# A change to a kernel

A Trainium2 kernel in raw Bass. Each change is traced through the code before it is run; then its result is given, and at the end why.

## The inputs

The reference program's inputs, by name, type and shape:

~~~text
L0_attn_x: float32 [4, 512, 256]
L0_attn_W_K: float32 [16, 128, 256]
L0_attn_W_Q: float32 [16, 128, 256]
L0_attn_W_V: float32 [16, 128, 256]
L0_attn_W_O: float32 [256, 2048]
L0_ffn_down_w: float32 [256, 128]
L0_ffn_down_b: float32 [128]
L0_ffn_up_w: float32 [128, 256]
L0_ffn_up_b: float32 [256]
L0_ffn_router_w: float32 [256, 8]
L0_ffn_router_b: float32 [8]
L0_ffn_shared_w1: float32 [128, 128]
L0_ffn_shared_b1: float32 [128]
L0_ffn_shared_w2: float32 [128, 128]
L0_ffn_shared_b2: float32 [128]
L0_ffn_core_w: float32 [256, 256]
L0_ffn_core_b: float32 [256]
L0_ffn_e0_w1: float32 [128, 128]
L0_ffn_e0_b1: float32 [128]
L0_ffn_e0_w2: float32 [128, 128]
L0_ffn_e0_b2: float32 [128]
L0_ffn_e1_w1: float32 [128, 256]
L0_ffn_e1_b1: float32 [256]
L0_ffn_e1_w2: float32 [256, 128]
L0_ffn_e1_b2: float32 [128]
L0_ffn_e2_w1: float32 [128, 384]
L0_ffn_e2_b1: float32 [384]
L0_ffn_e2_w2: float32 [384, 128]
L0_ffn_e2_b2: float32 [128]
L0_ffn_e3_w1: float32 [128, 512]
L0_ffn_e3_b1: float32 [512]
L0_ffn_e3_w2: float32 [512, 128]
L0_ffn_e3_b2: float32 [128]
L0_ffn_e4_w1: float32 [128, 128]
L0_ffn_e4_b1: float32 [128]
L0_ffn_e4_w2: float32 [128, 128]
L0_ffn_e4_b2: float32 [128]
L0_ffn_e5_w1: float32 [128, 256]
L0_ffn_e5_b1: float32 [256]
L0_ffn_e5_w2: float32 [256, 128]
L0_ffn_e5_b2: float32 [128]
L0_ffn_e6_w1: float32 [128, 384]
L0_ffn_e6_b1: float32 [384]
L0_ffn_e6_w2: float32 [384, 128]
L0_ffn_e6_b2: float32 [128]
L0_ffn_e7_w1: float32 [128, 512]
L0_ffn_e7_b1: float32 [512]
L0_ffn_e7_w2: float32 [512, 128]
L0_ffn_e7_b2: float32 [128]
L0_c: float32 [4, 256]
L0_wmod: float32 [256, 1536]
~~~

## The kernel

This version passes the check below. Parts that the changes do not touch are left out, as marked.

~~~python
from contextlib import ExitStack
import concourse.bass as bass
from concourse import mybir
F32 = mybir.dt.float32
F32R = mybir.dt.float32r
U32 = mybir.dt.uint32
ALU = mybir.AluOpType
ACT = mybir.ActivationFunctionType
AX = mybir.AxisListType
B, S, D, H, DH = 4, 512, 256, 16, 128
NU = B * H
NG = 4
HID = [128, 256, 384, 512, 128, 256, 384, 512]
NC = sum(HID) // 128
EXPERT = [e for e, h in enumerate(HID) for _ in range(h // 128)]
LAG = 3
EULER = 2.718281828459045
WARM = 60, 16, 12
INV = 1.0 / float(DH) ** 0.5
BIG = 3.0e38
F_W1, F_DOWN, F_CORE, F_SH1, F_SH2, F_UP, F_RT = 0, 2560, 2816, 3328, 3456, 3584, 3840
F_END = 3856
W2_END = NC * 128
C_ID, C_MASK, C_EXM, C_IOTA, C_COST, C_RB, C_ONE, C_END = 0, 128, 640, 800, 808, 816, 824, 832
B_DOWN, B_SH1, B_B1, B_SH2, B_END = 0, 1, 2, 22, 23
P_OFF = [0, 128, 384, 768]
S_AT = [(1, 0), (2, 256), (1, 128), (0, 0)]
S_ORDER = [(1, [0, 2]), (0, [3]), (2, [1])]
T_BLK = [(0, 4), (4, 3), (8, 2), (7, 1)]
def unit(u):
    return u // 16, (u % 16) // 4, u % 4
def attention_plan():
    pre, post = {}, {}
    fill = {}
    def put(where, i, *events):
        where.setdefault(i, []).extend(events)
    put(post, 0, ("ms",))
    for b in (1, 2, 3):
        i = (0, 2, 5)[b - 1]
        if b == 1:
            put(pre, i, ("h", b, 0))
            put(post, i, ("h", b, 1))
            continue
        fill[i] = [[("st", b, 0)], [("st", b, 1)], [("st", b, 2)], [("st", b, 3)]]
        fill[i + 1] = [[("nm", b, 0)], [("nm", b, 1)]]
        put(post, i + 1, ("h", b, 0))
        put(post, i + 2, ("h", b, 1))
    for n in range(4, 16):
        put(pre, 16 * (n // 4 - 1) + 5 + 2 * (n % 4), ("wh", n))
    for n in range(16, 20):
        put(pre, 34 + n, ("wh", n))
    for b in range(2):
        fill[54 + 4 * b] = [[("st", B + b, k)] for k in range(4)]
        fill[55 + 4 * b] = [[("nm", B + b, 0)], [("nm", B + b, 1)]]
        put(post, 55 + 4 * b, ("h2", b, 0))
        put(post, 56 + 4 * b, ("h2", b, 1))
        put(post, 57 + 4 * b, ("r", b))
    fill[58] = [[("rs", 0, 1), ("rs", 0, 2)]] + fill[58]
    put(post, 58, *[("rp", 0, c) for c in range(4)])
    fill[59] += [[], [("rs", 0, 3)], [("rs", 0, 4)]]
    fill[60] = [[("rs", 0, k)] for k in range(5, 10)]
    fill[61] = [[("rs", 0, k)] for k in range(10, 15)]
    put(post, 61, ("wt", 0))
    fill[62] = [[("st", 6, 0), ("st", 6, 1)], [("st", 6, 2)], [("st", 6, 3)], [("nm", 6, 0), ("nm", 6, 1)]]
    put(post, 61, ("wh", 20), ("ld", 22))
    plan = [("mod0",)] + [("st", 0, k) for k in range(4)] + [
        ("silu",), ("nb", 0), ("nm", 0, 0), ("nm", 0, 1), ("mod",), ("wh", 0), ("ld", 2),
        ("h", 0, 0), ("h", 0, 1), ("wh", 1), ("ld", 3),
        ("q", 0), ("st", 1, 0), ("st", 1, 1), ("k", 0), ("wh", 2), ("ld", 4), ("S", 0), ("st", 1, 2), ("st", 1, 3),
        ("q", 1), ("ri", 0), ("k", 1), ("norm", 0), ("nb", 1), ("ty", 0), ("nm", 1, 0), ("nm", 1, 1), ("v", 0, 0),
        ("mg",), ("tr", 0), ("S", 1), ("q", 2), ("ri", 1), ("k", 2), ("norm", 1), ("ty", 1), ("pt", 0), ("mh",), ("v", 0, 1),
        ("wh", 3), ("tr", 1)]
    loads = {0: [5]}
    for i, events in pre.items():
        for ev in events:
            if ev[0] == "wh":
                loads.setdefault(i + 1, []).append(ev[1] + 2)
    for i in range(NU):
        steps = list(fill.get(i, []))
        def add(*events):
            for ev in events:
                plan.append(ev)
                if steps and ev[0] in ("S", "q", "wo", "z", "v"):
                    plan.extend(steps.pop(0))
        if i + 2 < NU:
            add(("S", i + 2))
        if i + 3 < NU:
            add(("q", i + 3))
        if i + 2 < NU:
            add(("ri", i + 2))
        if i + 3 < NU:
            add(("k", i + 3))
        if i + 2 < NU:
            add(("norm", i + 2))
        if i >= 2:
            add(("wo", i // 2 - 1, i % 2))
        if i + 2 < NU:
            add(("ty", i + 2), ("v", i // 2 + 1, i % 2))
        if i + 1 < NU:
            add(("pt", i + 1))
        add(*pre.get(i, []))
        add(("z", i))
        if i + 2 < NU:
            add(("tr", i + 2))
        plan += [("ld", n) for n in loads.get(i, [])]
        plan += [ev for group in steps for ev in group]
        plan += post.get(i, [])
        if i + 2 == NU:
            plan += [("dn", 0), ("b1",)]
    return plan
def ffn_plan():
    last = NU // 2 - 1
    at = {}
    def put(t, j, *events):
        at.setdefault((t, j), []).extend(events)
    put(0, 0, ("wh", 21))
    put(0, 0, ("rs", 1, 1))
    put(0, 1, ("rs", 1, 2), ("wo", last, 0))
    put(0, 2, ("wo", last, 1), ("wl", 0), ("wl", 1))
    put(0, 3, ("wh", 22))
    for k in range(3):
        put(0, 2 + k, ("d0", k))
    put(0, 4, ("h2", 2, 0))
    put(0, 5, ("h2", 2, 1), ("wl", 2), ("wl", 3))
    for k, j in enumerate((6, 7, 8, 9)):
        put(0, j, ("st", 7, k))
    for c in range(3):
        put(0, 9 + c, ("dta", c))
    put(0, 12, ("dt",), ("nm", 7, 0))
    put(0, 14, ("nm", 7, 1))
    put(0, 16, ("h2", 3, 0))
    put(0, 16, ("hs", 0, 0))
# ... lines 133 to 138 left out
        def at_(i, *events):
            put(*divmod(i, NC + 1), *events)
# ... lines 141 to 176 left out
def EXP_OF(n):
    t, j = divmod(n, NC + 1)
    return t, (0 if j == 0 else 1 + EXPERT[j - 1])
MISC = {"h": True, "q": True, "k": True, "v": True, "z": True, "wo": False, "h2": True, "r": False,
        "dn": True, "up": False, "wt": False, "D": False, "mg": False, "ms": False, "dt": False}
BY_V = (0, 1, 21, 22)
ACT_NM = ((0, 1), (1, 0), (1, 1))
OWN = [("acc", B - 1, 8)]
def build(nc, x, ct, wmod, wat, wfa, wfb, cst, bcol, b2, ub, cb, out, scr, scw):
    plan = attention_plan() + ffn_plan()
    use, rd = {}, {}
    for ev in plan:
        if ev[0] in MISC:
# ... lines 190 to 200 left out
    for ev in plan:
        if ev[0] in ("h", "h2"):
            wo_before[ev] = sum(1 for w in plan[:plan.index(ev)] if w[0] == "wo")
    with ExitStack() as ctx:
        def sb(name, cols, dt=F32, parts=128):
            return ctx.enter_context(nc.sbuf_tensor(name, [parts, cols], dt))
        def sem(name):
            return ctx.enter_context(nc.semaphore(name))
        hh, hl = sb("hh", 4096, F32R), sb("hl", 4096, F32R)
        W = [sb("W0", 8192, F32R), sb("W1", 8192, F32R)]
        X = sb("X", 4096)
# ... lines 212 to 215 left out
        gab = sb("gab", 1024 + 1280)
        bc = sb("bc", B_END)
        rows = sb("rows", 128 + 1024, parts=8)
        oub = sb("oub", 256)
        modt = sb("modt", 32)
        sil = sb("sil", 24)
        mv = sb("mv", 8 + 24)
        rs = sb("rs", 16)
        sm = sb("sm", 4)
        nb = sb("nb", 4)
        ri = sb("ri", 4)
# ... lines 227 to 234 left out
        with ExitStack() as att:
            def sa(name, cols, dt=F32):
                return att.enter_context(nc.sbuf_tensor(name, [128, cols], dt))
            qk = sa("qk", 2048, F32R)
            PB = sa("PB", 1280)
# ... lines 240 to 249 left out
        PS = [ctx.enter_context(nc.psum_tensor(f"S{n}", [128, 512], F32)) for n in range(3)]
        PT = [ctx.enter_context(nc.psum_tensor(f"T{n}", [128, 512], F32)) for n in range(2)]
        M = [ctx.enter_context(nc.psum_tensor(f"M{n}", [128, 512], F32)) for n in range(3)]
# ... lines 253 to 257 left out
        s_ct, s_wm, s_wm2, s_c, s_b, s_bc, s_g, s_gb = (sem(n) for n in ("s_ct", "s_wm", "s_wm2", "s_c", "s_b", "s_bc", "s_g", "s_gb"))
        s_st = [sem("s_st0"), sem("s_st1")]
        s_wh, s_wl, s_wd, s_w1 = sem("s_wh"), sem("s_wl"), sem("s_wd"), sem("s_w1")
        s_sil, s_mod, s_mc, s_gr, s_gd = (sem(n) for n in ("s_sil", "s_mod", "s_mc", "s_gr", "s_gd"))
        mf, mh, me = sem("mf"), sem("mh"), sem("me")
# ... lines 263 to 265 left out
        s_v, s_a, s_mh = sem("s_v"), sem("s_a"), sem("s_mh")
# ... lines 267 to 269 left out
        s_y, s_hs, s_xg, s_xl = (sem(n) for n in ("s_y", "s_hs", "s_xg", "s_xl"))
# ... lines 271 to 279 left out
        s_fin, s_out = sem("s_fin"), sem("s_out")
        def bank(ev):
            return M[use[ev] % 3]
        def hi_done(eng, n):
            eng.wait_ge(s_w1, 1) if n == 1 else eng.wait_ge(s_wh, n + (n == 0))
        def lo_done(eng, n):
            if n in BY_V:
                eng.wait_ge(s_wd, 1 + BY_V.index(n))
            else:
                eng.wait_ge(s_wl, n - 1)
        def hT(b, k):
            s = slice(b * 1024 + k * 512, b * 1024 + k * 512 + 512)
            return hh[:, s], hl[:, s]
        def hTc(b, k, c):
            s = slice(b * 1024 + k * 512 + c * 128, b * 1024 + k * 512 + c * 128 + 128)
            return hh[:, s], hl[:, s]
        def wt(slot, at, n):
            return W[slot][:, at:at + n], W[slot][:, 4096 + at:4096 + at + n]
        def z_half(u, c2):
            e = u % 2
            return 2 * e + c2 if u // 2 % 2 == 0 else e + 2 * c2
        def zs(u):
            n, m = z_half(u, 0), z_half(u, 1)
            both = zt[:].rearrange("p (s a n) -> p s a n", s=4, a=2)[:, n:m + 1:m - n]
            return both[:, :, 0], both[:, :, 1]
        def zc(u, c2, c):
            o = z_half(u, c2) * 512 + 128 * c
            return zt[:, o:o + 128], zt[:, o + 256:o + 384]
        def P_blocks(i, j0, n):
            a = P_OFF[i] + 128 * j0
            return PB[:, a:a + 128 * n].rearrange("p (j s c) -> p j c s", s=32, c=4)
        def Y_blocks(k, n):
            return Yt.rearrange("p (c k r) -> p k c r", c=4, k=10)[:, k:k + 3 * n - 2:3]
        def pt_block(t, j):
            k, n = T_BLK[j]
            return t[:].rearrange("p (b k r) -> p k b r", b=4, k=10)[:, k:k + n]
        def u_at(t):
            o = (t % 2) * 1024
            return ur[:, o:o + 512], ur[:, o + 512:o + 1024]
        def gx_at(t, k):
            o = (t % 2) * 1024 + k * 512
            return gxh[:, o:o + 512], gxl[:, o:o + 512]
        def acc_at(t):
            return stage[:, 1024 + (t % 2) * 512:1536 + (t % 2) * 512]
        def Gs(n):
            o = (n % 4) * 1024
            return Gr[:, o:o + 512], Gr[:, o + 512:o + 1024]
        def wb_at(i):
            o = (i % 2) * 512
            return (gab if i % 4 < 2 else tmp)[:, o:o + 512]
        def wT(t):
            return rows[0:8, 128 + (t % 2) * 512:640 + (t % 2) * 512]
        def xn_at(ev):
            return stage[:, 0:1024] if ev[:2] == ("h2", 3) else tmp[:]
        def lane(pair, a, n):
            return pair[0][:, a:a + n], pair[1][:, a:a + n]
        def piece(n):
            if n < 16:
                return wat[n // 4][:, (n % 4) * 1024:(n % 4) * 1024 + 1024], (n // 4) % 2, (n % 4) * 1024, 1024
            if n < 20:
                a = (n - 16) * 1024
                w = min(1024, F_END - a)
                return wfa[:, a:a + w], 0, a, w
            a = (n - 20) * 1024
            w = min(1024, W2_END - a)
            return wfb[:, a:a + w], 1, a, w
        def piece_after(n):
            if n < 8:
                return None
            if n < 20:
                return ("wo", 8 * (n // 4) - 9, 1)
            return ("v", NU // 2 - 1, 1)
# ... lines 352 to 354 left out
        def _(sp):
            def load(n):
                src, _, _, w = piece(n)
                sp.dma_start(stage[:, (n % 2) * 1024:(n % 2) * 1024 + w], src).then_inc(s_st[n % 2], 16)
            def load_x(b):
                sp.dma_start(X[:, b * 1024:b * 1024 + 1024], x[:, b * 1024:b * 1024 + 1024]).then_inc(s_x[b], 16)
            for n, done in enumerate((s_x[0], s_xh)):
                sp.dma_start(X[:, 512 * n:512 * n + 512], x[:, 512 * n:512 * n + 512]).then_inc(done, 16)
            sp.dma_start(cc[:, 0:128], cst[:, 0:128]).then_inc(s_id, 16)
            sp.dma_start(PB[:, 0:1024], wmod[:, 0:1024]).then_inc(s_wm, 16)
            load(0)
            load(1)
            sp.dma_start(cc[:, 128:], cst[:, 128:]).then_inc(s_c, 16)
            load_x(1)
            sp.dma_start(X[:, 2048:4096], wmod[:, 1024:3072]).then_inc(s_wm2, 16)
            for ev in plan:
                if ev[0] == "ms":
                    sp.wait_ge(mf, use[ev] + 1)
                    load_x(2)
                    load_x(3)
                elif ev[0] == "ld":
                    n = ev[1]
                    lo_done(sp, n - 2)
                    load(n)
                elif ev[0] == "wt":
                    t = ev[1]
                    sp.wait_ge(me, use[ev] + 1)
                    sp.dma_start(scw[8 * t:8 * t + 8, :], wT(t)).then_inc(s_ws[t], 16)
                elif ev[0] == "wl":
                    i = ev[1]
                    sp.wait_ge(s_ws[i // 8], 16)
                    if i < 2:
                        sp.wait_ge(me, use[("wo", NU // 2 - 1, 1)] + 1)
                    elif i < 4:
                        sp.wait_ge(mf, use[("h2", 2, 1)] + 1)
                    else:
                        sp.wait_ge(s_ac, acc_no[divmod(i - 4, 8)[0], (i - 4) % 8 + 1] + 1)
                    sp.dma_start(wb_at(i), scw[i:i + 1, :].broadcast_to([128, 512])).then_inc(s_wb[i % 4], 16)
                elif ev[0] == "tr":
                    u = ev[1]
                    sp.wait_ge(s_ty, u + 1)
                    if u >= 2:
                        sp.wait_ge(mf, use[("z", u - 2)] + 1)
                    for b in range(4):
                        src = Yt[32 * b:32 * b + 32, :].rearrange("p (c n) -> p c n", c=4)
                        sp.dma_start(ptl[u % 2][:, 320 * b:320 * b + 320].bitcast(F32), src).then_inc(s_pt[u % 2], 16)
                elif ev == ("z", NU - 1):
                    sp.wait_ge(s_gd, 32)
                    sp.wait_ge(s_pt[1], 64 * (NU // 2))
                    flat = scr[1].rearrange("(o b) n -> o (b n)", o=1)
                    sp.dma_start(gab[:, 1024:2048], flat.broadcast_to([128, 1024])).then_inc(s_gb, 16)
                elif ev[0] == "up" and (ev[2] == 1 or ev[1] == B - 1):
                    _, t, c = ev
                    sp.wait_ge(s_fin, 2 * t + c + 1)
                    s = slice(t * 1024 + 512 * c * (t == B - 1), t * 1024 + 512 * (c + 1))
                    sp.dma_start(out[:, s], X[:, s]).then_inc(s_out, 16)
            sp.wait_ge(s_out, 16 * (B + 1))
        @block.gpsimd
        def _(pool):
            pool.memset(rs[:, 12:16], -0.5).then_inc(s_mh, 1)
            pool.memset(ebase[:], float(EULER)).then_inc(s_mh, 1)
            pool.dma_start(bc[:], bcol).then_inc(s_bc, 16)
            pool.dma_start(rows[:, 0:128], b2).then_inc(s_b, 16)
            pool.dma_start(oub[:], ub.broadcast_to([128, 256])).then_inc(s_b, 16)
            pool.dma_start(gab[:, 0:256], cb.broadcast_to([128, 256])).then_inc(s_b, 16)
            ln_no = 0
            for ev in plan:
                if ev[0] == "st" and ev[2] == 3:
                    if ln_no == 0:
                        pool.wait_ge(s_mh, 2)
                    pool.wait_ge(s_ve, ln_no + 1)
                    pool.tensor_tensor(rs[:, 4:8], rs[:, 0:4], rs[:, 12:16], ALU.pow).then_inc(s_r0, 1)
                    ln_no += 1
                if ev[0] == "mg":
                    rg, g1, g2 = rows[0:4, 640:1152], gab[0:4, 0:512], gab[0:4, 512:1024]
                    pool.wait_ge(s_ob, 2)
                    pool.wait_ge(me, use[ev] + 1)
                    pool.tensor_scalar(g2, rg, 0.0, 0.5, ALU.is_ge, ALU.subtract).then_inc(s_gr, 1)
                    pool.wait_ge(s_gr, 1)
                    pool.tensor_tensor(g1, rg, g2, ALU.mult).then_inc(s_gr, 1)
                    pool.wait_ge(s_gr, 2)
                    pool.tensor_scalar(g1, g1, 0.125, 4.0, ALU.max, ALU.mult).then_inc(s_gr, 1)
                    pool.wait_ge(s_gr, 3)
                    pool.tensor_tensor(rg, g1, g2, ALU.mult).then_inc(s_gr, 1)
                    pool.wait_ge(s_gr, 4)
                    for n in range(2):
                        pool.dma_start(scr[n], rows[0:4, 640 + 256 * n:896 + 256 * n]).then_inc(s_gd, 16)
                if ev[0] == "mh":
                    pool.wait_ge(s_gd, 32)
                    flat = scr[0].rearrange("(o b) n -> o (b n)", o=1)
                    pool.dma_start(gab[:, 0:1024], flat.broadcast_to([128, 1024])).then_inc(s_g, 16)
                if ev[0] == "acc" and ev[2] > 0 and ev not in OWN:
                    _, t, e = ev
                    i = 8 * t + e - 1
                    pool.wait_ge(s_ac, acc_no[(t, e)] + 1)
                    pool.wait_ge(s_pa, i) if i else None
                    pool.tensor_tensor(acc_at(t), acc_at(t), prod[:, (i % 2) * 512:(i % 2) * 512 + 512],
                                       ALU.add).then_inc(s_pa, 1)
                if ev[0] == "rp" or (ev[0] == "rs" and ev[2] == 9):
                    pool.wait_ge(s_rt, 15 * ev[1] + (3 if ev[0] == "rp" else 10))
                    if ev[0] == "rp":
                        w, dst, src = 8, rt[:, 64 + 8 * ev[2]:72 + 8 * ev[2]], rt[:, 32 + 8 * ev[2]:40 + 8 * ev[2]]
                    else:
                        w, dst, src = 4, rt[:, 168:172], rt[:, 160:164]
                    pool.tensor_tensor(dst, ebase[:, 0:w], src, ALU.pow).then_inc(s_le, 1)
                if ev == ("wh", 1):
                    _, slot, a, w = piece(1)
                    pool.wait_ge(s_st[1], 16)
                    pool.tensor_copy(wt(slot, a, w)[0], stage[:, 1024:2048]).then_inc(s_w1, 1)
                if ev[0] == "wh" and ev[1] not in BY_V:
                    n = ev[1]
                    _, slot, a, w = piece(n)
                    hi, lo = wt(slot, a, w)
                    hi_done(pool, n)
                    pool.tensor_tensor(lo, stage[:, (n % 2) * 1024:(n % 2) * 1024 + w], hi.bitcast(F32),
                                       ALU.subtract).then_inc(s_wl, 1)
                if ev[0] == "wo":
                    _, p, c2 = ev
                    a = unit(2 * p)[1] * 1024 + c2 * 512
                    pool.wait_ge(me, use[ev] + 1)
                    if p:
                        pool.wait_ge(s_y, 2 * p + c2 - 1)
                    pool.tensor_tensor(X[:, a:a + 512], X[:, a:a + 512], fb[:, c2 * 512:c2 * 512 + 512],
                                       ALU.add).then_inc(s_y, 1)
                if ev[0] == "pt":
                    u = ev[1]
                    for c in range(2):
                        s = slice(640 * c, 640 * c + 640)
                        pool.wait_ge(s_ph, 2 * u + c + 1)
                        pool.tensor_tensor(ptl[u % 2][:, s], ptl[u % 2][:, s].bitcast(F32),
                                           pth[u % 2][:, s].bitcast(F32), ALU.subtract).then_inc(s_pl, 1)
                if ev[0] == "hs":
                    _, t, k = ev
                    pool.wait_ge(me, use[("h2", t, 1)] + 1)
# ... lines 489 to 492 left out
                if ev[0] == "xb":
                    t = ev[1]
                    g = gab[:, 1024 + t * 256:1280 + t * 256]
                    if t:
                        pool.wait_ge(s_xb, 2 * t)
                    pool.wait_ge(s_xn, 2 * (B + t) + 2)
                    pool.wait_ge(s_gb, 16)
                    pool.tensor_tensor(gob[:], oub[:], g, ALU.mult).then_inc(s_xb, 1)
                    pool.wait_ge(s_xb, 2 * t + 1)
                    y = X[:, t * 1024:t * 1024 + 1024].rearrange("p (a n) -> p a n", a=4)
                    gg = gob[:].rearrange("p (a n) -> p a n", a=1)
                    pool.tensor_tensor(y, y, gg.broadcast_to([128, 4, 256]), ALU.add).then_inc(s_xb, 1)
                if ev[0] == "up" and ev[1] < B - 1:
                    _, t, c = ev
# ... lines 507 to 511 left out
        def _(act):
            act.dma_start(sil[:, 0:8], ct).then_inc(s_ct, 16)
            def exps(u, ns):
                for n in ns:
                    bk, chunks = S_ORDER[n]
                    act.wait_ge(s_M, 3 * u + n + 1)
                    if u > 0 and n == 0:
                        act.wait_ge(s_ty, u)
                    for i in chunks:
                        w = 128 * (i + 1)
                        a = S_AT[i][1]
                        ins = act.activation(PB[:, P_OFF[i]:P_OFF[i] + w], PS[bk][:, a:a + w], ACT.Exp,
                                             bias=nb[:, i:i + 1], scale=-1.0, accum_out=sm[:, i:i + 1])
                    ins.then_inc(s_E, 1)
            for ev in plan:
                kind = ev[0]
                if kind == "mod0":
                    act.wait_ge(s_ct, 16)
                    act.activation(sil[:, 8:16], sil[:, 0:8], ACT.Exp, scale=-1.0).then_inc(s_sil, 1)
                elif kind == "b1":
                    act.wait_ge(s_bc, 16)
                    act.activation(g0[:, 0:20], bc[:, B_B1:B_B1 + 20], ACT.Gelu).then_inc(s_g0, 1)
                elif kind == "wh" and ev[1] != 1:
                    n = ev[1]
                    _, slot, a, w = piece(n)
                    act.wait_ge(s_st[n % 2], 16 * (n // 2 + 1))
                    if piece_after(n):
                        act.wait_ge(mf, use[piece_after(n)] + 1)
                    act.copy(wt(slot, a, w)[0], stage[:, (n % 2) * 1024:(n % 2) * 1024 + w]).then_inc(s_wh, 1)
                elif kind == "nm" and ev[1:] in ACT_NM:
                    _, n, k = ev
                    b = n % B
                    act.wait_ge(s_nb, n + 1)
                    if n and k == 0:
                        act.wait_ge(mf, tmp_read[n - 1])
                    for c in (2 * k, 2 * k + 1):
                        s = slice(b * 1024 + 256 * c, b * 1024 + 256 * c + 256)
                        ins = act.activation(tmp[:, 256 * c:256 * c + 256], X[:, s], ACT.Identity,
                                             bias=rs[:, 8 + c:9 + c], scale=rs[:, 4 + c:5 + c])
                    ins.then_inc(s_xn, 1)
                elif kind in ("h", "h2"):
                    _, b, k = ev
                    o = 0 if kind == "h" else 16
                    act.wait_ge(mf, use[ev] + 1)
                    if use[ev] == 0:
                        act.wait_ge(s_mc, 1)
                    act.wait_ge(s_y, wo_before[ev])
                    bias = modt[:, o + 4 * k + b:o + 4 * k + b + 1]
                    scale = modt[:, o + 8 + 4 * k + b:o + 9 + 4 * k + b]
                    act.activation(hT(b, k)[0], bank(ev)[:], ACT.Identity, bias=bias, scale=scale).then_inc(mh, 1)
                    act.activation(bank(ev)[:], bank(ev)[:], ACT.Identity, bias=bias, scale=scale).then_inc(s_v, 1)
                elif kind == "norm":
                    u = ev[1]
                    act.wait_ge(s_ri, u + 1)
                    for i in (1, 0, 2, 3):
                        p = PB[:, P_OFF[i]:P_OFF[i] + 128 * (i + 1)]
                        act.activation(p, p, ACT.Copy, scale=ri[:, i:i + 1]).then_inc(s_P3, 1)
                elif kind in ("q", "k", "v", "z"):
                    act.wait_ge(mf, use[ev] + 1)
                    if kind == "q":
                        dst = qk[:, 0:512]
                    elif kind == "k":
                        dst = qk[:, 1024:1536]
                    elif kind == "v":
                        o = (ev[1] % 2) * 1024 + ev[2] * 512
                        dst = vh[:, o:o + 512]
                    else:
                        dst = zs(ev[1])[0]
                    src = bank(ev)[:].rearrange("p (s n) -> p s n", s=2) if kind == "z" else bank(ev)[:]
                    act.copy(dst, src).then_inc(mh, 1)
                    if kind == "q" and ev[1] >= 2:
                        exps(ev[1] - 1, [1, 2])
                elif kind == "S":
                    u = ev[1]
                    exps(u, [0] if 1 <= u < NU - 1 else [0, 1, 2])
                elif kind == "pt":
                    u = ev[1]
                    act.wait_ge(s_pt[u % 2], 64 * (u // 2 + 1))
# ... lines 590 to 592 left out
                elif kind == "dn":
                    t = ev[1]
                    act.wait_ge(mf, use[ev] + 1)
                    if t:
                        act.wait_ge(me, use[("dn", t - 1)] + 1)
                    act.activation(u_at(t)[0], bank(ev)[:], ACT.Gelu,
                                   bias=bc[:, B_DOWN:B_DOWN + 1]).then_inc(mh, 1)
                    act.activation(bank(ev)[:], bank(ev)[:], ACT.Gelu,
                                   bias=bc[:, B_DOWN:B_DOWN + 1]).then_inc(s_v, 1)
                elif kind == "gx":
                    _, t, k = ev
# ... lines 604 to 606 left out
                    act.wait_ge(s_hs, 2 * t + k + 1)
                    act.activation(stage[:, 512:1024], stage[:, 0:512], ACT.Gelu).then_inc(s_v, 1)
                    act.activation(gx_at(t, k)[0], stage[:, 0:512], ACT.Gelu).then_inc(s_xg, 1)
                elif kind == "w1":
                    n = ev[1]
                    t, j = divmod(n, NC + 1)
                    bias = bc[:, B_SH1:B_SH1 + 1] if j == 0 else bc[:, B_B1 + j - 1:B_B1 + j]
                    act.wait_ge(s_f1, n + 1)
                    act.activation(Gs(n)[0], PS[n % 3][:], ACT.Gelu, bias=bias).then_inc(s_gh, 1)
                    act.activation(PS[n % 3][:], PS[n % 3][:], ACT.Gelu, bias=bias).then_inc(s_v, 1)
        @block.tensor
        def _(pe):
            def mm3(o, lhs, rhs, start, stop, **kw):
                pe.matmul(o, lhs[0], rhs[0], start=start, stop=False, **kw)
                pe.matmul(o, lhs[0], rhs[1], start=False, stop=False, **kw)
                return pe.matmul(o, lhs[1], rhs[0], start=False, stop=stop, **kw)
            pe.wait_ge(s_z, 1)
            def warm(n):
                for _ in range(n):
                    pe.matmul(PT[0][:, 0:128], Dz[:], Dz[:], start=True, stop=True)
            warm(WARM[0])
            ln_no = 0
            for ev in plan:
                kind = ev[0]
                if kind in MISC:
                    m = use[ev]
                    o = bank(ev)
                    if m >= 3:
                        pe.wait_ge(me, m - 2)
                if kind == "mod":
# ... lines 637 to 640 left out
                    for n in range(4):
                        for k in range(2):
                            ins = pe.matmul(PS[0][:, 4 * n:4 * n + 4], wm[:, k, 128 * n:128 * n + 128], sl[:, k, :],
                                            start=(k == 0), stop=(k == 1))
                    ins.then_inc(s_mod, 1)
                    warm(WARM[1])
                elif kind == "mg":
                    pe.wait_ge(s_wm2, 16)
                    wm = X[:, 2048:4096].rearrange("p (k n) -> p k n", k=2)
                    for k in range(2):
                        ins = pe.matmul(o[0:4, :], sl[:, k, :], wm[:, k, 0:512], start=(k == 0), stop=(k == 1))
                    ins.then_inc(mf, 1)
                elif kind == "ms":
                    for n in range(4):
                        for k in range(2):
# ... lines 656 to 692 left out
                elif kind == "S":
                    u = ev[1]
                    pe.wait_ge(me, use[("k", u)] + 1)
                    if u == 0:
                        pe.wait_ge(s_mc, 1)
                    q = (qk[:, 0:512], qk[:, 512:1024])
                    kk = (qk[:, 1024:1536], qk[:, 1536:2048])
# ... lines 700 to 747 left out
                elif kind == "w1":
# ... lines 749 to 756 left out
                    a = F_SH1 if j == 0 else F_W1 + 128 * (j - 1)
                    mm3(PS[n % 3][:], wt(0, a, 128), u_at(t), True, True).then_inc(s_f1, 1)
                elif kind == "w2":
                    n = ev[1]
                    t, j = divmod(n, NC + 1)
                    X_ = acc_no[EXP_OF(n)]
# ... lines 763 to 785 left out
                elif kind == "dt":
                    pe.wait_ge(s_dc, 1)
                    pe.matmul(o[0:8, 128:256], g0[:, 180:188], ident, start=True, stop=False)
                    pe.matmul(o[0:8, 128:256], cc[0:8, C_ONE:C_ONE + 8], rows[0:8, 0:128],
                              start=False, stop=True).then_inc(mf, 1)
                elif kind == "wt":
# ... lines 792 to 814 left out
        def _(v):
            chain = [0]
            s_l = ctx.enter_context(nc.semaphore("s_l"))
            def link(ins):
                chain[0] += 1
                ins.then_inc(s_l, 1)
                v.wait_ge(s_l, chain[0])
            def bcast(ap, shape):
                return ap.broadcast_to(shape)
            def per(ap):
                return bcast(ap.rearrange("p (a n) -> p a n", n=1), [128, 4, 8])
            def router(ev, b, k):
# ... lines 827 to 833 left out
                if k == 0:
                    v.wait_ge(mf, use[ev] + 1)
                    if b:
                        v.wait_ge(s_rt, 15 * b)
                    o = bank(ev)[:, 0:64].rearrange("p (a n) -> p a n", a=4)
                    link(v.tensor_tensor(L3, o[:, :, 0:8], bcast(rb, [128, 4, 8]), ALU.add))
                    v.tensor_tensor(L3, L3, o[:, :, 8:16], ALU.add).then_inc(me, 1)
                    v.wait_ge(me, use[ev] + 1)
                    return v.tensor_tensor(L3, L3, bcast(co, [128, 4, 8]), ALU.subtract)
                if k == 1:
                    return v.tensor_reduce(mx, L3, AX.X, ALU.max)
                if k == 2:
                    return v.tensor_tensor(e3, L3, per(mx), ALU.subtract)
                if k == 3:
                    v.wait_ge(s_le, 5 * b + 4)
# ... lines 849 to 851 left out
                if k == 5:
                    return v.tensor_tensor(pr3, pr3, per(mx), ALU.mult)
                if k == 6:
                    for c in range(4):
# ... lines 856 to 863 left out
                if k == 9:
                    return v.tensor_tensor(rt[:, 160:164], rt[:, 129:160:8], rt[:, 128:160:8], ALU.subtract)
                if k == 10:
                    v.wait_ge(s_le, 5 * b + 5)
                    return v.tensor_scalar(ga_, ee, 1.0, None, ALU.add)
                if k == 11:
                    return v.reciprocal(ga_, ga_)
                if k == 12:
                    v.tensor_tensor(e3, io4, per(L[:, 0:32:8]), ALU.is_equal)
                    v.tensor_tensor(pr3, io4, per(L[:, 1:32:8]), ALU.is_equal)
                    return v.tensor_tensor(gb_, ga_, ee, ALU.mult)
                if k == 13:
                    v.tensor_tensor(e3, e3, per(ga_), ALU.mult)
                    return v.tensor_tensor(pr3, pr3, per(gb_), ALU.mult)
                return v.tensor_tensor(wg[:, 32 * b:32 * b + 32].rearrange("p (a n) -> p a n", a=4), e3, pr3, ALU.add)
            def silu():
                v.wait_ge(s_ct, 16)
                v.wait_ge(s_sil, 1)
                link(v.tensor_scalar(sil[:, 16:24], sil[:, 8:16], 1.0, None, ALU.add))
                link(v.reciprocal(sil[:, 16:24], sil[:, 16:24]))
                v.tensor_tensor(sil[:, 16:24], sil[:, 16:24], sil[:, 0:8], ALU.mult).then_inc(s_sil, 1)
            xv = 0
            for ev in plan:
                kind = ev[0]
                if kind == "mod0":
                    v.memset(Dz[:], 0).then_inc(s_z, 1)
                elif kind == "mod":
                    v.wait_ge(s_mod, 1)
                    v.tensor_copy(modt[:, 0:8], PS[0][:, 0:8])
                    v.tensor_scalar(modt[:, 8:16], PS[0][:, 8:16], 1.0, None, ALU.add).then_inc(s_mc, 1)
                elif kind == "mg":
                    v.wait_ge(s_b, 48)
                    v.wait_ge(s_bc, 16)
                    v.tensor_tensor(oub[:], oub[:], gab[:, 0:256], ALU.add).then_inc(s_ob, 1)
                    v.tensor_scalar(bc[:, B_SH2:B_SH2 + 1], bc[:, B_SH2:B_SH2 + 1], 0.1, None, ALU.mult).then_inc(s_ob, 1)
                    v.wait_ge(mf, use[ev] + 1)
                    v.tensor_copy(rows[0:4, 640:1152], bank(ev)[0:4, :]).then_inc(me, 1)
                elif kind == "ms":
                    v.wait_ge(mf, use[ev] + 1)
                    v.tensor_copy(modt[:, 16:24], bank(ev)[:, 0:8])
                    v.tensor_scalar(modt[:, 24:32], bank(ev)[:, 8:16], 1.0, None, ALU.add).then_inc(me, 1)
                elif kind == "wh" and ev[1] in BY_V:
                    n = ev[1]
                    _, slot, a, w = piece(n)
                    hi, lo = wt(slot, a, w)
                    hi_done(v, n)
                    v.tensor_tensor(lo, stage[:, (n % 2) * 1024:(n % 2) * 1024 + w], hi.bitcast(F32), ALU.subtract)\
                     .then_inc(s_wd, 1)
                elif kind == "silu":
                    silu()
                elif kind == "st":
                    _, n, k = ev
                    b = n % B
                    if k == 0:
                        if n < B:
                            v.wait_ge(s_x[b], 16)
                        else:
                            v.wait_ge(s_y, 2 * (25 + 2 * b) + 2)
                        if n:
                            v.wait_ge(s_xn, 2 * n)
                    if n == 0 and k == 1:
                        v.wait_ge(s_xh, 16)
                    if k < 2:
                        for c in (2 * k, 2 * k + 1):
                            ins = v.bn_stats(mv[:, 8 + 6 * c:14 + 6 * c], X[:, b * 1024 + 256 * c:b * 1024 + 256 * c + 256])
                        ins.then_inc(s_st_, 1)
                    elif k == 2:
                        v.wait_ge(s_st_, 3 * n + 2)
                        for c in range(4):
                            ins = v.bn_aggr(mv[:, 2 * c:2 * c + 2], mv[:, 8 + 6 * c:14 + 6 * c])
                        ins.then_inc(s_st_, 1)
                    else:
                        v.wait_ge(s_st_, 3 * n + 3)
                        v.tensor_scalar(rs[:, 0:4], mv[:, 1:8:2], 1e-5, None, ALU.add).then_inc(s_ve, 1)
                elif kind == "nb":
                    n = ev[1]
                    v.wait_ge(s_r0, n + 1)
                    v.scalar_tensor_tensor(out=rs[:, 8:12], in0=mv[:, 0:8:2], scalar=-1.0, in1=rs[:, 4:8],
                                           op0=ALU.mult, op1=ALU.mult).then_inc(s_nb, 1)
                elif kind == "nm" and ev[1:] not in ACT_NM:
                    _, n, k = ev
                    b = n % B
                    dst = stage[:, 0:1024] if n == 7 else tmp[:]
                    if n == 7:
                        v.wait_ge(s_wd, 1 + BY_V.index(22))
                    elif n:
                        v.wait_ge(mf, tmp_read[n - 1])
                    v.wait_ge(s_r0, n + 1)
                    for c in (2 * k, 2 * k + 1):
                        ins = v.tensor_scalar(dst[:, 256 * c:256 * c + 256],
                                              X[:, b * 1024 + 256 * c:b * 1024 + 256 * c + 256],
                                              mv[:, 2 * c:2 * c + 1], rs[:, 4 + c:5 + c], ALU.subtract, ALU.mult)
                    ins.then_inc(s_xn, 1)
                elif kind in ("h", "h2"):
                    _, b, k = ev
                    hi, lo = hT(b, k)
                    xv += 1
                    v.wait_ge(mh, rd[ev] + 1)
                    v.wait_ge(s_v, xv)
                    v.tensor_tensor(lo, bank(ev)[:], hi.bitcast(F32), ALU.subtract).then_inc(me, 1)
                elif kind in ("q", "k", "v", "z"):
                    v.wait_ge(mh, rd[ev] + 1)
                    if kind == "q":
                        hi, lo = qk[:, 0:512], qk[:, 512:1024]
                    elif kind == "k":
                        hi, lo = qk[:, 1024:1536], qk[:, 1536:2048]
                    elif kind == "v":
                        o = (ev[1] % 2) * 1024 + ev[2] * 512
                        s = slice(o, o + 512)
                        hi, lo = vh[:, s], vl[:, s]
                    else:
                        hi, lo = zs(ev[1])
                    src = bank(ev)[:].rearrange("p (s n) -> p s n", s=2) if kind == "z" else bank(ev)[:]
                    v.tensor_tensor(lo, src, hi.bitcast(F32), ALU.subtract).then_inc(me, 1)
                elif kind == "S":
                    u = ev[1]
                    if u > 0:
                        v.wait_ge(s_E, 3 * u)
                    else:
                        v.wait_ge(s_c, 16)
                    for n, (bk, chunks) in enumerate(S_ORDER):
                        v.wait_ge(s_S, 3 * u + n + 1)
                        for i in chunks:
                            a, w = S_AT[i][1], 128 * (i + 1)
                            ins = v.tensor_tensor_reduce(PS[bk][:, a:a + w], PS[bk][:, a:a + w],
                                                         mask[:, 512 - w:512], -INV, BIG, ALU.add, ALU.min,
                                                         nb[:, i:i + 1])
                        ins.then_inc(s_M, 1)
                elif kind == "ri":
                    u = ev[1]
                    v.wait_ge(s_E, 3 * u + 3)
                    if u:
                        v.wait_ge(s_P3, 4 * u)
                    v.reciprocal(ri[:], sm[:]).then_inc(s_ri, 1)
                elif kind == "ty":
                    u = ev[1]
                    if u:
# ... lines 1001 to 1007 left out
                elif kind == "wo":
# ... lines 1009 to 1013 left out
                    if p == 0:
                        v.wait_ge(s_g, 16)
                    ga = gab[:, b * 256:b * 256 + 256].rearrange("p (a n) -> p a n", a=1)
                    v.tensor_tensor(fb[:, c2 * 512:c2 * 512 + 512].rearrange("p (a n) -> p a n", a=2),
                                    bank(ev)[:].rearrange("p (a n) -> p a n", a=2), bcast(ga, [128, 2, 256]),
                                    ALU.mult).then_inc(me, 1)
                elif kind in ("r", "rs"):
                    b, k = ev[1], (0 if kind == "r" else ev[2])
# ... lines 1022 to 1024 left out
                elif kind == "d0":
# ... lines 1026 to 1028 left out
                    if k == 0:
                        v.wait_ge(s_g0, 1)
                        a = g0[:, 0:20].rearrange("p (a n) -> p a n", n=1)
                        ex = cc[:, C_EXM:C_EXM + 160].rearrange("p (a n) -> p a n", n=8)
                        v.tensor_tensor(gz, ex, bcast(a, [128, 20, 8]), ALU.mult).then_inc(s_d0, 1)
                    elif k == 1:
                        v.wait_ge(s_d0, 1)
                        v.tensor_copy(z3[:, :, 0:8], gz).then_inc(s_d0, 1)
                    else:
                        v.wait_ge(s_d0, 2)
                        v.tensor_tensor(z3[:, :, 8:16], gz, z3[:, :, 0:8].bitcast(F32), ALU.subtract).then_inc(s_gz, 1)
                elif kind == "dta" and ev[1] == 2:
                    o = bank(("dt",))
                    v.wait_ge(s_dt, 1)
                    link(v.tensor_copy(g0[:, 180:188], o[:, 0:8]))
                    v.tensor_tensor(g0[:, 180:188], g0[:, 180:188], o[:, 8:16], ALU.add).then_inc(s_dc, 1)
                elif kind == "dt":
                    o = bank(ev)
                    v.wait_ge(mf, use[ev] + 1)
                    v.tensor_copy(Dm[0:8, :], o[0:8, 128:256]).then_inc(me, 1)
                elif kind == "wt":
# ... lines 1050 to 1052 left out
                    elif ev[1] >= 2:
                        v.wait_ge(s_ws[ev[1] - 2], 16)
                        v.wait_ge(mf, use[("D", ev[1] - 2)] + 1)
                    v.tensor_copy(wT(ev[1]), bank(ev)[0:8, :]).then_inc(me, 1)
                elif kind == "D":
                    t = ev[1]
                    if t == 0:
                        v.wait_ge(s_pa, 8)
                        v.wait_ge(mf, use[ev] + 1)
                        v.tensor_tensor(acc_at(t), acc_at(t), bank(ev)[:], ALU.add).then_inc(me, 1)
                    else:
                        v.wait_ge(mf, use[ev] + 1)
                        if t >= 2:
                            v.wait_ge(s_oc, t - 1)
                        v.tensor_scalar(acc_at(t), bank(ev)[:], bc[:, B_SH2:B_SH2 + 1], None, ALU.add).then_inc(me, 1)
                elif kind == "acc" and ev not in OWN:
                    _, t, e = ev
                    n = acc_no[(t, e)]
                    v.wait_ge(s_o, n + 1)
                    if e == 0:
# ... lines 1073 to 1076 left out
                        else:
                            v.wait_ge(me, use[("D", t)] + 1)
                            v.scalar_tensor_tensor(out=acc_at(t), in0=PT[n % 2][:], scalar=0.1, in1=acc_at(t),
                                                   op0=ALU.mult, op1=ALU.add).then_inc(s_ac, 1)
                    else:
                        i = 8 * t + e - 1
# ... lines 1083 to 1085 left out
                        v.tensor_tensor(prod[:, (i % 2) * 512:(i % 2) * 512 + 512], PT[n % 2][:], wb_at(i),
                                        ALU.mult).then_inc(s_ac, 1)
                elif kind == "o" and ev[1] == B - 1:
                    t, i = B - 1, 8 * B - 1
# ... lines 1090 to 1101 left out
                elif kind == "o":
# ... lines 1103 to 1108 left out
                    link(v.tensor_copy(oh[:], acc_at(t)))
                    v.tensor_tensor(ol[:], acc_at(t), oh[:].bitcast(F32), ALU.subtract).then_inc(s_oc, 1)
                elif kind == "dn":
                    v.wait_ge(mh, rd[ev] + 1)
                    xv += 1
                    v.wait_ge(s_v, xv)
                    hi, lo = u_at(ev[1])
                    v.tensor_tensor(lo, bank(ev)[:], hi.bitcast(F32), ALU.subtract).then_inc(me, 1)
                elif kind == "gx":
                    _, t, k = ev
                    xv += 1
                    v.wait_ge(s_xg, 2 * t + k + 1)
                    v.wait_ge(s_v, xv)
                    hi, lo = gx_at(t, k)
                    v.tensor_tensor(lo, stage[:, 512:1024], hi.bitcast(F32), ALU.subtract).then_inc(s_xl, 1)
                elif kind == "w1":
                    n = ev[1]
                    xv += 1
                    v.wait_ge(s_gh, n + 1)
                    v.wait_ge(s_v, xv)
                    hi, lo = Gs(n)
                    v.tensor_tensor(lo, PS[n % 3][:], hi.bitcast(F32), ALU.subtract).then_inc(s_gl, 1)
                elif kind == "up":
                    _, t, c2 = ev
# ... lines 1133 to 1140 left out
                    v.tensor_tensor(f, bank(ev)[:].rearrange("p (a n) -> p a n", a=2), bcast(g, [128, 2, 256]),
                                    ALU.mult).then_inc(me, 1)
                    if t == B - 1:
                        v.wait_ge(me, use[ev] + 1)
# ... lines 1145 to 1147 left out
def kernel(**inputs):
# ... lines 1149 to 1151 left out
    A = {k: np.asarray(v) for k, v in inputs.items()}
    f = "L0_ffn_"
    def rowsplit(w):
        k = w.shape[0] // 128
        return w.reshape(k, 128, -1).transpose(1, 0, 2).reshape(128, -1)
    def perhead(w):
        return w.reshape(4, 4, 128, 2, 128).transpose(0, 4, 3, 1, 2).reshape(4, 128, 1024)
# ... lines 1159 to 1165 left out
    bcol = np.concatenate([A[f + "down_b"][:, None], A[f + "shared_b1"][:, None], b1,
                           A[f + "shared_b2"][:, None]], 1)
    b2 = np.stack([A[f"{f}e{e}_b2"] for e in range(8)])
# ... lines 1169 to 1188 left out
    for name, a in ins.items():
        arrays["in_" + name] = np.ascontiguousarray(a)
        aps[name] = nc.dram_tensor("in_" + name, a.shape, F32, kind="ExternalInput").ap()
    out = nc.dram_tensor("out_0", (128, 4096), F32, kind="ExternalOutput").ap()
    scr = nc.dram_tensor("scr", (2, 4, 256), F32, kind="Internal").ap()
    scw = nc.dram_tensor("scw", (8 * B, 512), F32, kind="Internal").ap()
# ... lines 1195 to 1199 left out
~~~

## The check

Each version is built for the chip and then run in the instruction-level simulator with its race detector on. The run must end, and the outputs must be finite and agree with the reference within bounds. A version can fail by a data race, a semaphore race, a deadlock, NaN or inf, wrong values, a read of memory that it has not written, or a refusal by the build. The simulator fills memory that was never written with NaN and refuses most reads of bytes that still belong to an earlier tile.

## Change 1, to the kernel above

~~~diff
--- before.py
+++ after.py
@@ -15,7 +15,7 @@
 EXPERT = [e for e, h in enumerate(HID) for _ in range(h // 128)]
 LAG = 3
 EULER = 2.718281828459045
-WARM = 60, 16, 12
+WARM = 60, 0, 8
 INV = 1.0 / float(DH) ** 0.5
 BIG = 3.0e38
 F_W1, F_DOWN, F_CORE, F_SH1, F_SH2, F_UP, F_RT = 0, 2560, 2816, 3328, 3456, 3584, 3840
@@ -34,7 +34,6 @@
     fill = {}
     def put(where, i, *events):
         where.setdefault(i, []).extend(events)
-    put(post, 0, ("ms",))
     for b in (1, 2, 3):
         i = (0, 2, 5)[b - 1]
         if b == 1:
@@ -66,11 +65,13 @@
     plan = [("mod0",)] + [("st", 0, k) for k in range(4)] + [
         ("silu",), ("nb", 0), ("nm", 0, 0), ("nm", 0, 1), ("mod",), ("wh", 0), ("ld", 2),
         ("h", 0, 0), ("h", 0, 1), ("wh", 1), ("ld", 3),
-        ("q", 0), ("st", 1, 0), ("st", 1, 1), ("k", 0), ("wh", 2), ("ld", 4), ("S", 0), ("st", 1, 2), ("st", 1, 3),
-        ("q", 1), ("ri", 0), ("k", 1), ("norm", 0), ("nb", 1), ("ty", 0), ("nm", 1, 0), ("nm", 1, 1), ("v", 0, 0),
-        ("mg",), ("tr", 0), ("S", 1), ("q", 2), ("ri", 1), ("k", 2), ("norm", 1), ("ty", 1), ("pt", 0), ("mh",), ("v", 0, 1),
-        ("wh", 3), ("tr", 1)]
-    loads = {0: [5]}
+        ("q", 0), ("k", 0), ("wh", 2), ("ld", 4), ("mg",), ("S", 0), ("mv",), ("st", 1, 0), ("st", 1, 1),
+        ("ri", 0), ("q", 1), ("st", 1, 2), ("st", 1, 3), ("k", 1), ("norm", 0), ("nb", 1), ("ty", 0),
+        ("nm", 1, 0), ("nm", 1, 1), ("v", 0, 0), ("tr", 0),
+        ("S", 1), ("q", 2), ("ri", 1), ("k", 2), ("pt", 0), ("mh",), ("norm", 1), ("ty", 1), ("v", 0, 1), ("ms",),
+        ("tr", 1)]
+    put(post, 1, ("wh", 3), ("ld", 5))
+    loads = {}
     for i, events in pre.items():
         for ev in events:
             if ev[0] == "wh":
@@ -413,10 +414,6 @@
         def _(pool):
             pool.memset(rs[:, 12:16], -0.5).then_inc(s_mh, 1)
             pool.memset(ebase[:], float(EULER)).then_inc(s_mh, 1)
-            pool.dma_start(bc[:], bcol).then_inc(s_bc, 16)
-            pool.dma_start(rows[:, 0:128], b2).then_inc(s_b, 16)
-            pool.dma_start(oub[:], ub.broadcast_to([128, 256])).then_inc(s_b, 16)
-            pool.dma_start(gab[:, 0:256], cb.broadcast_to([128, 256])).then_inc(s_b, 16)
             ln_no = 0
             for ev in plan:
                 if ev[0] == "st" and ev[2] == 3:
@@ -461,6 +458,10 @@
                     _, slot, a, w = piece(1)
                     pool.wait_ge(s_st[1], 16)
                     pool.tensor_copy(wt(slot, a, w)[0], stage[:, 1024:2048]).then_inc(s_w1, 1)
+                    pool.dma_start(bc[:], bcol).then_inc(s_bc, 16)
+                    pool.dma_start(rows[:, 0:128], b2).then_inc(s_b, 16)
+                    pool.dma_start(oub[:], ub.broadcast_to([128, 256])).then_inc(s_b, 16)
+                    pool.dma_start(gab[:, 0:256], cb.broadcast_to([128, 256])).then_inc(s_b, 16)
                 if ev[0] == "wh" and ev[1] not in BY_V:
                     n = ev[1]
                     _, slot, a, w = piece(n)
@@ -559,7 +560,8 @@
                     bias = modt[:, o + 4 * k + b:o + 4 * k + b + 1]
                     scale = modt[:, o + 8 + 4 * k + b:o + 9 + 4 * k + b]
                     act.activation(hT(b, k)[0], bank(ev)[:], ACT.Identity, bias=bias, scale=scale).then_inc(mh, 1)
-                    act.activation(bank(ev)[:], bank(ev)[:], ACT.Identity, bias=bias, scale=scale).then_inc(s_v, 1)
+                    if ev != ("h", 0, 0):
+                        act.activation(bank(ev)[:], bank(ev)[:], ACT.Identity, bias=bias, scale=scale).then_inc(s_v, 1)
                 elif kind == "norm":
                     u = ev[1]
                     act.wait_ge(s_ri, u + 1)
@@ -891,13 +893,13 @@
                     v.wait_ge(s_mod, 1)
                     v.tensor_copy(modt[:, 0:8], PS[0][:, 0:8])
                     v.tensor_scalar(modt[:, 8:16], PS[0][:, 8:16], 1.0, None, ALU.add).then_inc(s_mc, 1)
-                elif kind == "mg":
+                elif kind == "mv":
                     v.wait_ge(s_b, 48)
                     v.wait_ge(s_bc, 16)
                     v.tensor_tensor(oub[:], oub[:], gab[:, 0:256], ALU.add).then_inc(s_ob, 1)
                     v.tensor_scalar(bc[:, B_SH2:B_SH2 + 1], bc[:, B_SH2:B_SH2 + 1], 0.1, None, ALU.mult).then_inc(s_ob, 1)
-                    v.wait_ge(mf, use[ev] + 1)
-                    v.tensor_copy(rows[0:4, 640:1152], bank(ev)[0:4, :]).then_inc(me, 1)
+                    v.wait_ge(mf, use[("mg",)] + 1)
+                    v.tensor_copy(rows[0:4, 640:1152], bank(("mg",))[0:4, :]).then_inc(me, 1)
                 elif kind == "ms":
                     v.wait_ge(mf, use[ev] + 1)
                     v.tensor_copy(modt[:, 16:24], bank(ev)[:, 0:8])
@@ -957,6 +959,13 @@
                 elif kind in ("h", "h2"):
                     _, b, k = ev
                     hi, lo = hT(b, k)
+                    if ev == ("h", 0, 0):
+                        v.wait_ge(mf, use[ev] + 1)
+                        v.wait_ge(s_mc, 1)
+                        link(v.tensor_scalar(PS[1][:], bank(ev)[:], modt[:, 8:9], modt[:, 0:1], ALU.mult, ALU.add))
+                        v.wait_ge(mh, rd[ev] + 1)
+                        v.tensor_tensor(lo, PS[1][:], hi.bitcast(F32), ALU.subtract).then_inc(me, 1)
+                        continue
                     xv += 1
                     v.wait_ge(mh, rd[ev] + 1)
                     v.wait_ge(s_v, xv)
~~~

### Trace

1. Hunks in order.
 - `WARM` becomes `60, 0, 8`: warm-up matmul counts.
 - `("ms",)` leaves `post[0]`.
 - The prologue is reordered: `mg` before `S 0`, a new `mv`, `ms` after `v 0 1`, `wh 3`/`ld 5` to `post[1]`, and `loads` starts empty.
 - Four Pool DMAs into `bc`, `rows`, `oub` and `gab` move behind `wh 1`.
 - ACT skips its second activation, with its `s_v`, for `("h",0,0)`.
 - The DVE body of `mg` runs at `mv`.
 - DVE gets its own `("h",0,0)` path through `PS[1]`.

2. `WARM[1]` = 0 gives `range(0)`, so no matmul is issued. The surrounding `ins.then_inc(s_mod, 1)` is attached to a real matmul. The use of `WARM[2]` is left out, and the visible warm body only writes `PT[0]`.

3. Do the bank counts still agree? The MISC order is now h00=0, h01=1, q0=2, k0=3, mg=4, q1=5, k1=6, v00=7, q2=8, k2=9, v01=10, ms=11. DVE raises `me` at `mv` for mg. Between `mg` and `mv` stands only `S 0`, which raises no `me`. The fifth increment is therefore mg's, and q1's is the sixth. PE at mg (m=4) needs `me >= 2`, which h00 and h01 supply. PE at k1 (m=6) needs 4, and PE at v00 (m=7) needs 5, which is mg's release of M[1]. `mv` is no MISC key, so it takes no slot.

4. Can mg now hang or read early? PE waits `s_wm2` 16 for `X[:, 2048:4096]`; SP issues that load before walking the plan. Pool's `mg` waits `s_ob` 2 and `me` 5, both from DVE at `mv`. DVE needs `s_b` 48 and `s_bc` 16 there. Pool issued those DMAs at `wh 1`, earlier in its own stream, behind `s_st[1]` 16 from SP's unconditional `load(1)`. DVE's `S 0` needs PE, whose wait is `me` 4, already given by k0. Pool's `st 1 3` follows its mg, and DVE first needs it at `nb 1`, after `mv`. No cycle results.

5. Does a moved DMA overlap a reader? `bc` is first touched at `mv` behind `s_bc`. `oub` and `gab[:, 0:256]` are also behind full DMA counts. Pool overwrites `gab[0:4, ...]` only after `s_ob` 2, which follows DVE's read of it. `mh` refills `gab` after `s_gd` 32. The dt matmul's use of `rows[:, 0:128]` comes after mg's whole chain.

6. `ms` reads from the same load, `X[:, 2048:4096]`, as mg. SP waits `mf` 12 before `load_x(2)` and `load_x(3)`. PE completes matmuls in program order as the Trainium skill's tensor engine page says, so mg has read X by then as well. `st 2` still waits `s_x[2]`. SP's `tr 0` comes before this wait and `tr 1` after. PE reaches ms without needing `tr 1`, since the printed plan has only `pt 0` before it, fed by `tr 0`. ms's PE body is partly left out.

7. `wh 3`: ACT produces `s_wh` 3 (pieces 0, 2, 3), so `hi_done(3)` is right. Pool gives `s_wl` 2, which is `lo_done(3)`. SP's `ld 5` follows in `post[1]` and waits for it. Piece 4's `wh` is at i=5, and `ld 6` at i=6, so piece numbers remain in order and `s_st[1]` reads 48 for piece 5. The q, k and v users come with pieces 0, 1 and 2; piece 3's consumer appears to be `wo`, first at i=2, which follows `post[1]`. PE's wait for it is in left-out lines.

8. The exp order for u=0: DVE `ri 0` waits `s_E` 3, and ACT's `exps(0,[0,1,2])` sits at `S 0`, ahead of `q 1`. For u=1, ACT does group 0 at `S 1` and groups 1, 2 at `q 2`; `ri 1` follows and waits 6. ACT's `pt 0` before `norm 1` waits for `tr 0`, which needs only `ty 0`. Statistics for n=1 wait `s_xn` 2, so `mv` is not overwritten under `nm 0`.

9. `s_v` against `xv`: ACT omits one increment, and DVE's `continue` precedes `xv += 1`. The first shared one is h01 with 1 on both sides. ACT still raises `mh` for h00, so every `rd` value holds.

10. The new DVE arithmetic: `modt[:, 8:9]` is the scale and `modt[:, 0:1]` the bias, the same as ACT's indices for o=0, k=0, b=0. `v.wait_ge(s_mc, 1)` orders the same-engine scalar read. `link` orders the write of `PS[1]` with its read. `mh` precedes the read of `hi`, and the subtract has one PSUM input. The output to PSUM is fp32, 512 columns, one bank. Rounding differs from ACT's fused affine only in the last bits.

11. Does anything else hold `PS[1]`? mod uses `PS[0]`. PE's first score write to `PS[1]` waits `me` 4, which comes after h00's `me` 1 on DVE. That bank is closed.

12. Is M[0] itself safe? ACT waits `mf` 1 and `s_mc` 1 and reads `bank(ev)`; DVE waits exactly the same and reads it too. Nothing orders these two reads. No byte is changed by either: the ACT in-place write was removed and DVE writes elsewhere. PE's reuse at m=3 waits `me` 1, raised by DVE after `mh`, so both reads are finished. The Trainium skill's PSUM page says that on silicon even two reads of one bank and quadrant collide. The check names a bank conflict as a failure, yet a conventional race needs a write. Whether the simulator's detector counts read with read cannot be settled from the printed code. This remains the one open exposure.

13. Weighing: counters, slot releases, semaphore totals and the moved loads all agree, and no certain fault exists. The riskiest new access is DVE's read of M[0] beside ACT's. Its data hazards are closed by the use of `PS[1]` as destination and by `v.wait_ge(mh, rd[ev] + 1)` before `me`. The forecast is a pass, with a bank conflict as the alternative.

Verdict before the run: it passes the check (chance of passing: 60 in 100).

### Result

The version failed with a data race.

~~~text
PsumBankConflict: PSUM bank conflict (core 0): DVE READ(M0) and the earlier Activation READ(M0) both use PSUM bank 5, partitions 0-31, and nothing orders them: the earlier instruction is Activation instruction #6 and engine DVE is only synchronized with Activation instructions through #5.
Prior Instruction I-1349 : ACT Activation wait:S[s_y]>=0 out=[dt.float32r@hh_set:[[4096, 128], [1, 512]]] in=[dt.float32@M0_set:[[512, 128], [1, 512]], dt.float32@modt_set:[[32, 128], [1, 1]], dt.float32@modt_set+8:[[32, 128], [1, 1]], 0] func=ActivationFunctionType.Identity  update:S[mh]++1
Current Instruction I-9447 : DVE TensorScalarPtr wait:S[s_mc]>=1 out=[dt.float32@S1_set:[[512, 128], [1, 512]]] in=[dt.float32@M0_set:[[512, 128], [1, 512]], dt.float32@modt_set+8:[[32, 128], [1, 1]], dt.float32@modt_set:[[32, 128], [1, 1]]] op0=AluOpType.mult reverse0=False op1=AluOpType.add reverse1=False apply_transpose=False is_tensor_scalar_addr=False is_scalar_tensor_tensor=False is_tensor_tensor_scan=False negate_second_output=False  update:S[s_l]++1
~~~

## Trying a fix

Step 12 already found this fault. In the message, DVE's TensorScalarPtr reads M0 in PSUM bank 5, partitions 0-31, unordered against Activation #6, the Identity read that raises `mh`; DVE is synchronized only through #5. The `mh` wait must precede that `tensor_scalar`, not merely the subtract.

~~~diff
--- before.py
+++ after.py
@@ -963,6 +963,6 @@
                         v.wait_ge(mf, use[ev] + 1)
                         v.wait_ge(s_mc, 1)
+                        v.wait_ge(mh, rd[ev] + 1)
                         link(v.tensor_scalar(PS[1][:], bank(ev)[:], modt[:, 8:9], modt[:, 0:1], ALU.mult, ALU.add))
-                        v.wait_ge(mh, rd[ev] + 1)
                         v.tensor_tensor(lo, PS[1][:], hi.bitcast(F32), ALU.subtract).then_inc(me, 1)
                         continue
~~~

The wait covers Activation #6, whose completion raises `mh`, so the two reads of M0 are ordered. ACT does not need `PS[1]` to raise `mh`, so no cycle arises, and no count changes. `link` still orders the subtract, and `me` still follows both reads. The remaining risk is a fault hidden behind this early one, in the reordered prologue or in left-out PE lines; the traced counts agree, so a pass is more likely. Chance of passing: 77 in 100.

The patched version passed the check.

The pass confirms the cause: with the `mh` wait moved ahead of the read, the two accesses to M0 are ordered, so the patch cures the fault, though the patched version was not run on a chip. It gives up the overlap of ACT's and DVE's reads of M0 and keeps the rest of the change. The remaining `mf` wait is redundant behind `mh`.

## Why change 1 failed

The deciding rule is that two engines may not access one PSUM bank and quadrant unordered, two reads included; the PSUM page of the Trainium skill states it. In the first kernel `v.wait_ge(mh, rd[ev] + 1)` and `v.wait_ge(s_v, xv)` stood before DVE touched the bank. A chip would be harmed too whenever the reads overlap: that page measures such a pair as raising `PSUM_COLLISION`, mostly with wrong data.

The trace in hindsight. Step 12 found the exact pair and then left it open: "Whether the simulator's detector counts read with read cannot be settled from the printed code." Its sentence "The check names a bank conflict as a failure" goes beyond the printed list, which names a data race and no bank conflict. The page's rule that reads collide was nevertheless at hand, and the missing order was visible before the run.

Step 13 kept the bank conflict only as the alternative, wrote that "no certain fault exists", and pointed to `v.wait_ge(mh, rd[ev] + 1)` for the data hazards. In the failing version that line protected `hi` and the release through `me`; it stood behind the M0 read and could not order it. Step 11 cleared only the destination `PS[1]`.

The counts recount correctly: mg as the fifth `me`, `ms` waiting `mf` 12, `s_wh` 3 and `s_wl` 2 for piece 3, and `s_st[1]` at 48. The skipped `s_v` also matches the skipped `xv`. The pass of the patched version, which changed none of them, brought no second fault to light.

To carry over. When work on a PSUM bank is moved to a second engine, check that the two engines' accesses are ordered against each other, one way or the other, and not merely each behind the common producer. Two reads of one bank and quadrant need that order as well.
